# A change to a kernel

A Trainium2 kernel in raw Bass. Each change is traced through the code before it is run; then its result is given, and at the end why.

## The inputs

From the reference program:

~~~python
kernel_name = 'mk_macaron_d2_jaxref_r8_87f0fd'
~~~

The reference program's inputs, by name, type and shape:

~~~text
L0_attn_x: float32 [8, 256, 128]
L0_attn_ocr_context: float32 [4, 256, 128]
L0_attn_Wq: float32 [128, 128]
L0_attn_bq: float32 [128]
L0_attn_Wk: float32 [128, 128]
L0_attn_bk: float32 [128]
L0_attn_Wv: float32 [128, 128]
L0_attn_bv: float32 [128]
L0_attn_Wo: float32 [128, 128]
L0_attn_bo: float32 [128]
L0_attn_ocr_bias: float32 [128]
L0_ffn_Win: float32 [128, 64]
L0_ffn_bin_: float32 [64]
L0_ffn_W1: float32 [64, 16]
L0_ffn_b1: float32 [64, 16]
L0_ffn_W2: float32 [64, 16]
L0_ffn_b2: float32 [64]
L0_ffn_Wout: float32 [64, 128]
L0_ffn_bout: float32 [128]
L1_attn_W_dq: float32 [64, 128]
L1_attn_W_uq: float32 [128, 64]
L1_attn_W_dkv: float32 [64, 128]
L1_attn_W_uk: float32 [128, 64]
L1_attn_W_uv: float32 [128, 64]
L1_attn_W_o: float32 [128, 128]
L1_ffn_w_gate: float32 [352, 128]
L1_ffn_w_up: float32 [352, 128]
L1_ffn_w_down: float32 [128, 352]
~~~

## The kernel

This version passes the check below. Parts that the changes do not touch are left out, as marked.

~~~python
import numpy as np
import concourse.bass as bass
from concourse import mybir
from contextlib import ExitStack
B, S, D = 8, 256, 128
P = 128
H, HD = 16, 8
NT = B * S // P
M, INNER = 64, 16
KVL, QL = 64, 64
FI = 352
BLK = 16
NPART = 3
NQK = NPART * NPART * HD
NST = NQK + NPART
EPS = 1e-5
BAND = 2
BAND_UNIT = 10.0
QSCALE = BAND_UNIT / HD ** 0.5
HH = H // 2
HA = 6
NEG = -1e30
# ... lines 23 to 25 left out
PACKED = [("bin2", 1), ("w1", INNER), ("b1", INNER), ("w2", INNER), ("b2", 1), ("win", M), ("wout", D), ("bout", D),
# ... lines 27 to 30 left out
def build(nc, A, out_d):
# ... lines 32 to 35 left out
    def sem(name):
        if name not in sems:
            sems[name] = ctx.enter_context(nc.semaphore(name))
        return sems[name]
    with ctx:
# ... lines 41 to 43 left out
        bank = [psum[:, i] for i in range(8)]
        x = sb("x", [P, NT, D])
        ident = sb("ident", [P, P])
        identb = sb("identb", [P, P], bf16)
        bandm = sb("bandm", [P, P + BAND], bf16)
        bandm2 = sb("bandm2", [P, P + BAND], bf16)
        maskqk = sb("maskqk", [P, P], bf16)
        maskkq = sb("maskkq", [P, P], bf16)
        mhalf = sb("mhalf", [P, 4])
        band_f = sb("band_f", [P, P + 2 * BAND])
        mask_f = sb("mask_f", [P, P])
        mask_f2 = sb("mask_f2", [P, P])
# ... lines 56 to 68 left out
        wuk, wuv, lwoT, wdn = (packed(pk, PACKED, k) for k in ("wuk", "wuv", "lwoT", "wdn"))
# ... lines 70 to 77 left out
        wgn = sb("wgn", [P, 3, D])
        wun = sb("wun", [P, 3, D])
        wgT = sb("wgT", [D, FI])
        wuT = sb("wuT", [D, FI])
        wdT = sb("wdT", [P, 3, D])
# ... lines 83 to 100 left out
        v_b = two("v_b", [P, 2, H, 32])
        qst = [sb(f"qst{i}", [NST, HH, S], bf16) for i in range(4)]
        kst = [sb(f"kst{i}", [NST, HH, S], bf16) for i in range(4)]
# ... lines 104 to 107 left out
        nmp = two("nmp", [P, NPART, 32])
# ... lines 109 to 112 left out
        o_sb = two("o_sb", [P, 2, H, HD])
        oT = sb("oT", [D, 2, P])
        def quant_buffers(tag, width):
            return {k: sb(f"{tag}_{k}", [P, width]) for k in "vptq"} | \
                   {k: sb(f"{tag}_{k}", [P, width // BLK]) for k in ("am", "sc", "rr", "rs")}
        hbuf = quant_buffers("hb", 2 * FI)
        xbuf = quant_buffers("xb", 2 * D)
        fx_q = two("fx_q", [P, 2 * D])
        fxT = two("fxT", [D, 2 * P])
        sg = sb("sg", [P, 2, FI])
        hh = sb("hh", [P, 2, FI])
        hq = two("hq", [P, 2, FI])
# ... lines 125 to 130 left out
        def step(eng, which, ph, k):
            for name, v in ph["entry"].get((which, k), []):
                eng.wait_ge(sem(name), v)
            if which in ph:
                ph[which](eng, k + ph["first"], k % 2, lambda lag: 0 <= k - lag < ph["n"])
        def loop(eng, which, ph, lo, hi):
            if which in ph:
                with eng.Fori(lo // 2, hi // 2) as i:
                    ph[which](eng, 2 * i + ph["first"], 0, lambda lag: True)
                    ph[which](eng, 2 * i + (ph["first"] + 1), 1, lambda lag: True)
# ... lines 141 to 163 left out
        def ln_pool(pool, nu, par, nt):
            pool.wait_ge(sem("ln_veps"), nu + 1)
            nc.gpsimd.tensor_tensor(rstd[par][:, 0:nt], veps[par][:, 0:nt], mhalf[:, 0:nt], ALU.pow).then_inc(sem("ln_rstd"), 1)
        def xT_pe(pe, nu, tu, par):
            pe.wait_ge(sem("ln_xn"), nu + 1)
            wait(pe, "xT_copied", tu)
            for t in range(4):
                last = nc.tensor.transpose(bank[0][:, t * P:(t + 1) * P], xn[par][:, t], ident[:])
            last.then_inc(sem("xT_ps"), 1)
        def xT_act(act, tu, par, reader, count):
            act.wait_ge(sem("xT_ps"), tu + 1)
            wait(act, reader, count)
            nc.scalar.activation(xT[par][:], bank[0], ACT.Copy).then_inc(sem("xT_copied"), 1)
# ... lines 177 to 183 stand in the diff
                pe.wait_ge(sem("xT_copied"), u + (tu0 - f0) + 1)
                wait(pe, "f_s", u)
                nc.tensor.matmul(bank[1][0:M, 0:256], win[:], xT[par][:, 0:256], start=True, stop=True)
                nc.tensor.matmul(bank[1][M:P, 0:256], win[:], xT[par][:, 256:512], start=True, stop=True).then_inc(sem("f_sps"), 1)
            def pe_g(pe, u, par, js):
                if js[0] == 0:
                    wait(pe, "f_g", u - 1)
                for j in js:
                    if j < HA:
                        pe.wait_ge(sem("f_ha"), u * HA + (j + 1))
                    else:
                        pe.wait_ge(sem("f_hd"), u * nd + (j - HA + 1))
# ... lines 196 to 206 left out
            def pe_body(pe, k, par, there):
                if there(0):
                    xT_pe(pe, k + (nu0 - f0), k + (tu0 - f0), par)
# ... lines 210 to 216 left out
            def act_body(act, k, par, there):
                if there(0):
                    u = k
                    xT_act(act, u + (tu0 - f0), par, "f_sps", u - 1)
# ... lines 221 to 225 left out
                    for j in range(HA):
# ... lines 227 to 232 left out
            def dve_body(dve, k, par, there):
                if there(0):
                    nu = k + (nu0 - f0)
                    ln_stats(dve, nu, par, 4 * (k - f0), 4, x_ready(k - f0))
                if there(1):
                    u = k - 1
                    dve.wait_ge(sem("f_s"), u + 1)
                    wait(dve, "f_gps", u - 1)
# ... lines 241 to 246 stand in the diff
                    u = k - 2
                    dve.wait_ge(sem("f_ops"), u + 1)
                    dve.wait_ge(sem("f_xb"), u + 1)
                    xs = tiles(4 * (u - f0), 4).rearrange("p (a t) d -> p a (t d)", a=2)
                    nc.vector.scalar_tensor_tensor(xs, psum[:, 4 + 2 * par:6 + 2 * par, 0:2 * P], 0.5, xs, ALU.mult, ALU.add).then_inc(sem("f_x"), 1)
            def pool_body(pool, k, par, there):
# ... lines 253 to 258 stand in the diff
            p0, l0 = 4 * inst, inst == 0
            wq, wk, wv = (wqT, wkT, wvT) if l0 else (wq1, wk1, wv1)
            def pe_qkv(pe, u, par):
                pe.wait_ge(sem("xT_copied"), u + (tu0 - p0) + 1)
                wait(pe, "p_qf", u - 1)
# ... lines 264 to 269 left out
                last.then_inc(sem("p_vps"), 1)
            def saved(eng, u):
                wait(eng, f"p_dram{u % 2}", NSAVE * (u // 2 + 1))
            def act_first(act, u, par, which, tag):
                act.wait_ge(sem(f"p_{tag}ps"), u + 1)
# ... lines 275 to 277 left out
                ps = bank[(4 if which else 2) + par]
                if not l0:
                    how = dict(func=ACT.Copy)
# ... lines 281 to 284 left out
                nc.scalar.activation(qk_f[which][par][:], ps.rearrange("p (e t) -> p e t", e=2), **how)
                nc.scalar.activation(parts[which][par][:, :, 0], ps.rearrange("p (e t) -> p e t", e=2), **how).then_inc(sem(f"p_{tag}f"), 1)
            def act_second(act, u, par, which, tag):
                act.wait_ge(sem(f"p_{tag}r"), u + 1)
                nc.scalar.activation(parts[which][par][:, :, 1], qk_r[which][:], ACT.Copy).then_inc(sem(f"p_{tag}2"), 1)
# ... lines 290 to 293 left out
            def split_second(eng, ops, u, par, which, tag):
                eng.wait_ge(sem(f"p_{tag}2"), u + 1)
                ops.tensor_tensor(parts[which][par][:, :, 2], qk_r[which][:], parts[which][par][:, :, 1], ALU.subtract).then_inc(sem(f"p_{tag}parts"), 1)
            def sp_save(sp, u, par):
                sp.wait_ge(sem("p_qparts"), u + 1)
                sp.wait_ge(sem("p_kparts"), u + 1)
                for e in range(2):
                    el = bass.ds(2 * (u - p0) + e, 1)
                    for j in range(NPART):
                        sp.dma_start(q_dram[inst, el, :, j].rearrange("a i d h t -> (a d h) i t"), parts[0][par][:, e]).then_inc(sem(f"p_dram{par}"), 16)
                    sp.dma_start(k_dram[inst, el].rearrange("a j d h t -> (a d h) j t"), parts[1][par][:, e]).then_inc(sem(f"p_dram{par}"), 16)
            def dve_v(dve, u, par):
                dve.wait_ge(sem("p_vps"), u + 1)
                for t in range(4):
                    dst = v_all[:, bass.ds(4 * (u - p0) + t, 1)].rearrange("p a h d -> p (a h) d")
                    src = bank[1][:, t * P:(t + 1) * P].rearrange("p (h d) -> p h d", h=H)
                    if l0:
                        last = nc.vector.tensor_tensor(dst, src, bv[:].rearrange("p (h d) -> p h d", h=H), ALU.add)
                    else:
# ... lines 313 to 353 stand in the diff
        NROW = 16 * NPART
        def attn_phase(inst):
            l0 = inst == 0
            q0 = 4 * inst
            b0 = 8 * inst
            def heads(slot):
                return HH * (slot % 2)
            def sp_stack(sp, qd, slot):
                bpar = slot // 2
                el = bass.ds(2 * (qd - q0) + bpar, 1)
                wait(sp, "a_pv", PR * 4 * qd + PR * (slot - 3))
                hs = slice(heads(slot), heads(slot) + HH)
                sp.dma_start(qst[slot][0:NQK], q_dram[inst, el, :, :, :, hs].rearrange("a i j d h t -> (a i j d) h t")).then_inc(sem(f"a_stack{slot}"), 16)
                for i in range(NPART):
                    r = slice(i * NPART * HD, (i + 1) * NPART * HD)
                    sp.dma_start(kst[slot][r], k_dram[inst, el, :, :, hs].rearrange("a j d h t -> (a j d) h t")).then_inc(sem(f"a_stack{slot}"), 16)
            def pool_vb(pool, qd, bpar):
                wait(pool, "a_pv", PR * 4 * qd + PR * (2 * bpar - 2))
                nc.gpsimd.tensor_copy(v_b[bpar][:, :, :, 0:HD], v_all[:, bass.ds(4 * (qd - q0) + 2 * bpar, 2)]).then_inc(sem("a_vb"), 1)
            def sp_rows(sp, qd, slot):
                sp.wait_ge(sem("a_nTc"), 4 * qd + (slot + 1))
                for i in range(NPART):
                    sp.dma_start(qst[slot][NQK + i:NQK + i + 1].rearrange("o h (t q) -> o h t q", q=P),
                                 nmT[slot % 2][32 * i:32 * i + 2 * HH, :]).then_inc(sem(f"a_row{slot}"), 16)
            def pe_scores(pe, qd, slot, p):
                if p == 0:
                    pe.wait_ge(sem(f"a_stack{slot}"), NSTACK * (qd + 1))
                for e in range(2):
                    h = 2 * p + e
                    wait(pe, "a_max", HH * 4 * qd + (HH * slot + h - 1))
                    ps = bank[e]
                    q, k = qst[slot][0:NQK, h], kst[slot][0:NQK, h]
                    if l0:
                        nc.tensor.matmul(ps[:, 0:S], q[:, 0:P], k[:, 0:S], start=True, stop=True)
                        last = nc.tensor.matmul(ps[:, S:2 * S], q[:, P:S], k[:, 0:S], start=True, stop=True)
                    else:
                        nc.tensor.matmul(ps[:, 0:P], q[:, 0:P], k[:, 0:P], start=True, stop=False)
                        nc.tensor.matmul(ps[:, 0:P], identb[:], maskqk[:], start=False, stop=True)
                        nc.tensor.matmul(ps[:, P:2 * P], q[:, P:S], k[:, 0:P], start=True, stop=True)
                        nc.tensor.matmul(ps[:, 2 * P:3 * P], q[:, P:S], k[:, P:S], start=True, stop=False)
                        last = nc.tensor.matmul(ps[:, 2 * P:3 * P], identb[:], maskqk[:], start=False, stop=True)
                    last.then_inc(sem("a_s"), 1)
            def pe_shifted(pe, qd, slot, p):
                if p == 0:
                    pe.wait_ge(sem(f"a_row{slot}"), NROW * (qd + 1))
                wait(pe, "a_exp", PR * 4 * qd + (PR * slot + p - 1))
                for e in range(2):
                    h = 2 * p + e
                    ps = bank[4 + 2 * (p % 2) + e]
                    q, k = qst[slot][:, h], kst[slot][:, h]
                    if l0:
                        nc.tensor.matmul(ps[:, 0:P + BAND], k[:, 0:P], q[:, 0:P + BAND], start=True, stop=False)
                        nc.tensor.matmul(ps[:, 0:P + BAND], identb[:], bandm[:], start=False, stop=True)
                        nc.tensor.matmul(ps[:, P + BAND:S], k[:, 0:P], q[:, P + BAND:S], start=True, stop=True)
                        nc.tensor.matmul(ps[:, S:S + P - BAND], k[:, P:S], q[:, 0:P - BAND], start=True, stop=True)
                        nc.tensor.matmul(ps[:, S + P - BAND:2 * S], k[:, P:S], q[:, P - BAND:S], start=True, stop=False)
                        last = nc.tensor.matmul(ps[:, S + P - BAND:2 * S], identb[:], bandm2[:], start=False, stop=True)
                    else:
                        nc.tensor.matmul(ps[:, 0:P], k[:, 0:P], q[:, 0:P], start=True, stop=False)
                        nc.tensor.matmul(ps[:, 0:P], identb[:], maskkq[:], start=False, stop=True)
                        nc.tensor.matmul(ps[:, P:S], k[:, 0:P], q[:, P:S], start=True, stop=True)
                        nc.tensor.matmul(ps[:, S:S + P], k[:, P:S], q[:, P:S], start=True, stop=False)
                        last = nc.tensor.matmul(ps[:, S:S + P], identb[:], maskkq[:], start=False, stop=True)
                last.then_inc(sem("a_t"), 1)
            def pe_values(pe, qd, slot, p):
# ... lines 419 to 422 left out
                pe.wait_ge(sem("a_exp"), PR * 4 * qd + (PR * slot + p + 1))
                for e in range(2):
                    h = 2 * p + e
                    out = bank[2][32 * (h % 4):32 * (h % 4) + 32, (h // 4) * S:(h // 4 + 1) * S]
                    v = v_b[bpar][:, :, heads(slot) + h]
# ... lines 428 to 433 left out
            def pe_ouT(pe, qd, slot):
                pe.wait_ge(sem("a_ou"), 4 * qd + (slot + 1))
                wait(pe, "a_o", 4 * qd + slot)
                if l0:
                    wait(pe, "a_y", 2 * qd + slot // 2)
# ... lines 439 to 442 left out
            def pe_maxT(pe, qd, slot):
# ... lines 444 to 446 left out
                if l0 and slot % 2 == 0:
                    wait(pe, "a_y", 2 * qd + (slot // 2) - 1)
                nc.tensor.transpose(bank[3][0:NPART * 32, 0:P], nmp[slot % 2][:].rearrange("p i r -> p (i r)"), ident[:]).then_inc(sem("a_nT"), 1)
# ... lines 450 to 459 left out
            def act_exp(act, qd, slot, p):
                act.wait_ge(sem("a_t"), PR * 4 * qd + (PR * slot + p + 1))
                wait(act, "a_pv", PR * 4 * qd + (PR * (slot - 1) + p + 1))
                w = 2 * S if l0 else S + P
                scale = 1.0 / BAND_UNIT if l0 else 1.0 / HD ** 0.5
                nc.scalar.activation(pexp[p][:, :, 0:w], psum[:, 4 + 2 * (p % 2):6 + 2 * (p % 2), 0:w], ACT.Exp, scale=scale).then_inc(sem("a_exp"), 1)
            def act_maxT(act, qd, slot):
                act.wait_ge(sem("a_nT"), 4 * qd + (slot + 1))
                wait(act, f"a_row{(slot - 2) % 4}", NROW * (qd + (1 if slot >= 2 else 0)))
                nc.scalar.activation(nmT[slot % 2][:], bank[3][0:NPART * 32, 0:P], ACT.Copy).then_inc(sem("a_nTc"), 1)
            def act_ou(act, qd, slot):
                act.wait_ge(sem("a_pv"), PR * 4 * qd + PR * (slot + 1))
                wait(act, "a_ouT", 4 * qd + (slot - 1))
                nc.scalar.activation(ou[slot % 2][:].rearrange("p g t q -> p (g t q)"), bank[2], ACT.Copy).then_inc(sem("a_ou"), 1)
            def act_oT(act, qd, bpar):
                act.wait_ge(sem("a_oT"), 2 * qd + (bpar + 1))
                wait(act, "a_yps", 2 * qd + bpar)
                nc.scalar.activation(oT[:].rearrange("d t q -> d (t q)"), bank[3][:, 0:2 * P], ACT.Copy).then_inc(sem("a_oTc"), 1)
# ... lines 478 to 487 left out
            def dve_split(dve, qd, slot):
# ... lines 489 to 504 left out
                nc.vector.tensor_copy(nmp[slot % 2][:, :, 0:2 * HH], nmb[:]).then_inc(sem("a_nmp"), 1)
            def dve_norm(dve, qd, slot):
# ... lines 507 to 509 left out
                ps = bank[3].rearrange("p (t h r) -> p t h r", t=2, h=HH)
                nc.vector.reciprocal(rsum[:], ps[:, :, :, HD:HD + 1]).then_inc(sem("a_rs"), 1)
# ... lines 512 to 517 left out
                nc.vector.tensor_tensor(o_sb[slot // 2][:, :, heads(slot):heads(slot) + HH], ps[:, :, :, 0:HD],
                                        rsum[:].to_broadcast([P, 2, HH, HD]), ALU.mult).then_inc(sem("a_o"), 1)
            def dve_y(dve, qd, bpar):
                dve.wait_ge(sem("a_yps"), 2 * qd + (bpar + 1))
                xs = tiles(4 * (qd - q0) + 2 * bpar, 2)
                nc.vector.tensor_tensor(xs, bank[3][:, 0:2 * P].rearrange("p (t d) -> p t d", t=2), xs, ALU.add).then_inc(sem("a_y"), 1)
# ... lines 524 to 529 left out
            def unit(eng, which, qd, slot, has_prev, has_1, has_2, has_3):
# ... lines 531 to 533 left out
                if which == "sp":
# ... lines 535 to 546 left out
                for p in range(PR):
                    if which == "pe":
# ... lines 549 to 553 left out
                        elif has_prev:
                            pe_values(eng, *prev, PR - 1)
# ... lines 556 to 584 left out
            def prefetch(eng, which):
                if which == "sp":
                    eng.wait_ge(sem("p_dram0"), NSAVE * (2 * inst + 1))
                    for slot in range(3):
                        sp_stack(eng, q0, slot)
            def front(eng, which):
                for name, v in {"pe": [("p_v", 4 * inst + 4), ("p_qf", 4 * inst + 4), ("p_kf", 4 * inst + 4)],
                                "pool": [("p_v", 4 * inst + 4)],
                                "sp": [("p_dram0", NSAVE * (2 * inst + 2)), ("p_dram1", NSAVE * (2 * inst + 2))]}.get(which, []):
                    eng.wait_ge(sem(name), v)
                for slot in range(2):
                    if which == "pe":
                        for p in range(PR):
                            pe_scores(eng, q0, slot, p)
                    if which == "dve":
                        for p in range(PR):
                            dve_max(eng, q0, slot, p)
                        dve_split(eng, q0, slot)
                if which == "sp":
                    sp_rows(eng, q0, 0)
                if which == "pe":
                    pe_maxT(eng, q0, 0)
                if which == "act":
# ... lines 608 to 617 stand in the diff
                        for slot in range(4):
                            unit(eng, which, i, slot, True, True, True, True)
                else:
# ... lines 621 to 633 stand in the diff
                    if which == "pe":
                        pe_oT(eng, q0 + 3, 1)
                        pe_y(eng, q0 + 3, 1)
                    if which == "act":
                        act_oT(eng, q0 + 3, 1)
                    if which == "dve":
                        dve_y(eng, q0 + 3, 1)
                elif which == "pool":
                    pool_x(eng, q0 + 3, 1)
            return dict(prefetch=prefetch, front=front, quad=quad, back=back)
        STEPS = 9
        def quant_step(dve, n, src, width, bf, tag, count):
            nb = width // BLK
            def blocks(t):
                return t.rearrange("p (b k) -> p b k", k=BLK)
            am, sc, rr, rs = (bf[k][:, 0:nb] for k in ("am", "sc", "rr", "rs"))
            v, p, t, q = (bf[k][:, 0:width] for k in "vptq")
            if n == 1:
                wait(dve, f"{tag}s", count - 1)
            if n > 0:
                dve.wait_ge(sem(f"{tag}{n - 1}"), count)
            if n == 0:
                ins = nc.vector.tensor_reduce(am, blocks(src), AX.X, ALU.max, apply_absolute_value=True)
            elif n == 1:
                ins = nc.vector.tensor_scalar(sc, am, 1.0 / 6.0, 1e-12, ALU.mult, ALU.max)
            elif n == 2:
                ins = nc.vector.reciprocal(rr, sc)
            elif n == 3:
                ins = nc.vector.tensor_scalar(rs, rr, TIE_DOWN, None, ALU.mult)
            elif n == 4:
                return
            elif n == 5:
                ins = nc.vector.tensor_scalar(p.bitcast(i32), v.bitcast(i32), EXP_BITS, None, ALU.bitwise_and)
            elif n == 6:
                ins = nc.vector.tensor_scalar(p, p, 1.0, None, ALU.max)
            elif n == 7:
                ins = nc.vector.scalar_tensor_tensor(t, p, ROUND, v, ALU.mult, ALU.add)
            else:
                ins = nc.vector.scalar_tensor_tensor(q, p, -ROUND, t, ALU.mult, ALU.add)
            ins.then_inc(sem(f"{tag}{n}"), 1)
        def quant_v_pool(pool, src, width, bf, tag, count):
            nb = width // BLK
            pool.wait_ge(sem(f"{tag}3"), count)
            nc.gpsimd.tensor_tensor(bf["v"][:, 0:width].rearrange("p (b k) -> p b k", k=BLK), src.rearrange("p (b k) -> p b k", k=BLK),
                                    bf["rs"][:, 0:nb].unsqueeze(2).to_broadcast([P, nb, BLK]), ALU.mult).then_inc(sem(f"{tag}4"), 1)
        def quant_pool(pool, dst, width, bf, tag, count, readers):
            nb = width // BLK
            pool.wait_ge(sem(f"{tag}8"), count)
            for name, v in readers:
                wait(pool, name, v)
            nc.gpsimd.tensor_tensor(dst.rearrange("p (b k) -> p b k", k=BLK), bf["q"][:, 0:width].rearrange("p (b k) -> p b k", k=BLK),
                                    bf["sc"][:, 0:nb].unsqueeze(2).to_broadcast([P, nb, BLK]), ALU.mult).then_inc(sem(f"{tag}s"), 1)
        KB = (P, P, FI - 2 * P)
        def fp4_phase(inst, nu0, x_ready, entry):
            d0 = 8 * inst
            def pe_f(pe, u, par):
                pe.wait_ge(sem("xqs"), u + 1)
                wait(pe, "d_xT", u)
                for t in range(2):
                    last = nc.tensor.transpose(bank[0][:, t * P:(t + 1) * P], fx_q[par][:, t * D:(t + 1) * D], ident[:])
                last.then_inc(sem("d_xTps"), 1)
                pe.wait_ge(sem("d_xT"), u + 1)
                for t in range(2):
                    wait(pe, "d_sg", 2 * u + t - 1)
                    nc.tensor.matmul(bank[1 + t][:, 0:FI], fxT[par][:, t * P:(t + 1) * P], wgT[:], start=True, stop=True).then_inc(sem("d_gps"), 1)
                    wait(pe, "d_h", 2 * u + t - 1)
                    nc.tensor.matmul(bank[3 + t][:, 0:FI], fxT[par][:, t * P:(t + 1) * P], wuT[:], start=True, stop=True).then_inc(sem("d_ups"), 1)
            def pe_o(pe, u, par):
                pe.wait_ge(sem("hqs"), u + NW + 1)
                wait(pe, "d_hT", u)
                for c in range(3):
                    for t in range(2):
                        out = bank[5 + c // 2][0:KB[c], (c % 2) * 2 * P + t * P:(c % 2) * 2 * P + (t + 1) * P]
                        last = nc.tensor.transpose(out, hq[par][:, t, c * P:c * P + KB[c]], ident[:])
# ... lines 708 to 710 left out
                for t in range(2):
                    for c in range(3):
                        last = nc.tensor.matmul(bank[7][:, t * P:(t + 1) * P], hT[par][0:KB[c], c, t * P:(t + 1) * P], wdT[0:KB[c], c],
                                                start=(c == 0), stop=(c == 2))
                last.then_inc(sem("d_ops"), 1)
            def act_f(act, u, par):
                act.wait_ge(sem("d_xTps"), u + 1)
                wait(act, "d_ups", 2 * u - 2)
                nc.scalar.activation(fxT[par][:], bank[0][:, 0:2 * P], ACT.Copy).then_inc(sem("d_xT"), 1)
                for t in range(2):
                    act.wait_ge(sem("d_gps"), 2 * u + (t + 1))
                    wait(act, "d_h", 2 * u + t - 1)
                    nc.scalar.activation(sg[:, t], bank[1 + t][:, 0:FI], ACT.Silu).then_inc(sem("d_sg"), 1)
            def act_o(act, u, par):
                act.wait_ge(sem("d_hTps"), u + 1)
                wait(act, "d_ops", u)
                nc.scalar.activation(hT[par][:, 0:2].rearrange("p c t -> p (c t)"), bank[5], ACT.Copy)
                nc.scalar.activation(hT[par][0:KB[2], 2], bank[6][0:KB[2], 0:2 * P], ACT.Copy).then_inc(sem("d_hT"), 1)
            def dve_body(dve, k, par, there):
                nu = k + (nu0 - d0)
                if there(0):
                    ln_stats(dve, nu, par, 2 * (k - d0), 2, x_ready(k - d0))
                if there(2):
                    u = k - 2
                    wait(dve, "hq4", u + NW)
                    for t in range(2):
                        dve.wait_ge(sem("d_sg"), 2 * u + (t + 1))
                        dve.wait_ge(sem("d_ups"), 2 * u + (t + 1))
                        nc.vector.tensor_tensor(hh[:, t], bank[3 + t][:, 0:FI], sg[:, t], ALU.mult).then_inc(sem("d_h"), 1)
# ... lines 740 to 744 left out
                for n in range(STEPS):
                    if there(2):
                        quant_step(dve, n, hh[:].rearrange("p t n -> p (t n)"), 2 * FI, hbuf, "hq", k - 2 + NW + 1)
                    if there(0):
                        quant_step(dve, n, xn[par][:, 0:2].rearrange("p t d -> p (t d)"), 2 * D, xbuf, "xq", k + 1)
# ... lines 750 to 754 left out
            def pool_body(pool, k, par, there):
                if there(0):
                    ln_pool(pool, k + (nu0 - d0), par, 2)
                if there(2):
                    quant_v_pool(pool, hh[:].rearrange("p t n -> p (t n)"), 2 * FI, hbuf, "hq", k - 2 + NW + 1)
                if there(0):
                    quant_v_pool(pool, xn[par][:, 0:2].rearrange("p t d -> p (t d)"), 2 * D, xbuf, "xq", k + 1)
                if there(2):
                    quant_pool(pool, hq[par][:].rearrange("p t n -> p (t n)"), 2 * FI, hbuf, "hq", k - 2 + NW + 1, [("d_hTps", k - 3)])
                if there(0):
                    quant_pool(pool, fx_q[par][:], 2 * D, xbuf, "xq", k + 1, [("d_xTps", k - 1)])
# ... lines 766 to 775 left out
            return dict(pe=pe_body, act=act_body, dve=dve_body, pool=pool_body, first=d0, n=8, entry=entry)
        NW = 3
        def by_width(t):
            return t[:].rearrange("j (h d) -> j d h", d=HD)
        products = [(wq1, wdq, by_width(wuqT), 0),
                    (wq1T, wuqT[:], by_width(wdq), 0),
                    (veff, wuv, lwoT, 0),
                    (keffT, wuk, wq1T[:], 2),
# ... lines 784 to 842 stand in the diff
                            {("pe", 1): [("d_sg", 16), ("d_h", 16)],
                             ("pe", 2): [("d_hT", 8), ("d_x", 8)]}, {})
        attn_b = attn_phase(1)
        fp4_b = fp4_phase(1, 24, lambda t: ("a_x", t + 1) if isinstance(t, int) and t < 2 else ("a_x", 8),
                          {("pe", 1): [("a_max", HH * 32), ("a_o", 32)]})
        def program(eng, which):
            def run(ph, lo, hi):
                for k in range(lo, hi):
                    step(eng, which, ph, k)
            def both(ph, lo, hi, then):
# ... lines 853 to 882 stand in the diff
            both(ffn_b, 4, 6, fp4_a)
            run(fp4_a, 2, 4)
            loop(eng, which, fp4_a, 4, 8)
# ... lines 886 to 910 stand in the diff
                sp.wait_ge(sem("d_x"), 8 + 2 * (c + 1))
                sp.dma_start(ov[:, 4 * c:4 * c + 4], x[:, 4 * c:4 * c + 4]).then_inc(sem("out"), 16)
            sp.wait_ge(sem("out"), 4 * 16)
# ... lines 914 to 962 stand in the diff
            for j in range(INNER):
                last = v.tensor_scalar(dw2[:, j], ident[:], w2[:, j:j + 1], None, ALU.mult)
            v.tensor_tensor(w2b1[:], w2[:], b1[:], ALU.mult).then_inc(sem("c_v"), 1)
            dve.wait_ge(sem("c_v"), 1)
            v.tensor_reduce(b2s[:], w2b1[:, HA:INNER], AX.X, ALU.add).then_inc(sem("c_v"), 1)
# ... lines 968 to 970 left out
        @block.scalar
        def _(act):
            act.wait_ge(sem("c_small"), 1)
            program(act, "act")
# ... lines 975 to 981 stand in the diff
def pack(inputs):
    def two(a):
        return np.concatenate([a, a], axis=0)
    def by_width(a):
        return np.swapaxes(a.reshape(a.shape[:-1] + (H, HD)), -1, -2).reshape(a.shape)
# ... lines 987 to 989 left out
    have = dict(
# ... lines 991 to 995 left out
        wdn=g["L1_ffn_w_down"], wdq=g["L1_attn_W_dq"], wuqT=g["L1_attn_W_uq"].T, wdkv=g["L1_attn_W_dkv"])
    return (np.ascontiguousarray(np.concatenate([have[k] for k, _ in PACKED], axis=1)),
            np.ascontiguousarray(np.concatenate([have[k] for k, _ in PACKED64], axis=1)))
def kernel(**inputs):
    import concourse.bacc as bacc
    from concourse.bass_utils import run_bass_kernel_spmd as run
# ... lines 1002 to 1006 left out
    out_d = nc.dram_tensor("out_x", (B, S, D), mybir.dt.float32, kind="ExternalOutput").ap()
    build(nc, A, out_d)
    return run(nc, [arrays], core_ids=[0]).results[0]["out_x"]
~~~

## The check

Each version is built for the chip and then run in the instruction-level simulator with its race detector on. The run must end, and the outputs must be finite and agree with the reference within bounds. A version can fail by a data race, a semaphore race, a deadlock, NaN or inf, wrong values, a read of memory that it has not written, or a refusal by the build. The simulator fills memory that was never written with NaN and refuses most reads of bytes that still belong to an earlier tile.

## Change 1, to the kernel above

~~~diff
--- before.py
+++ after.py
@@ -177,7 +177,7 @@
         def bias_pool(pool, lo, nt, bias, ready, value, done):
             pool.wait_ge(sem(ready), value)
             nc.gpsimd.tensor_tensor(tiles(lo, nt), tiles(lo, nt), bias[:].unsqueeze(1).to_broadcast([P, nt, D]), ALU.add).then_inc(sem(done), 1)
-        def ffn_phase(inst, nu0, tu0, x_ready, entry):
+        def ffn_phase(inst, nu0, tu0, x_ready, entry, quantise={}):
             f0 = 4 * inst
             nd = INNER - HA
             def pe_s(pe, u, par):
@@ -241,6 +241,8 @@
                     for j in range(HA, INNER):
                         nc.vector.tensor_scalar(h_sb[1 - par][:, j], s_sb[1 - par][:], w1[:, j:j + 1], nb1[:, j:j + 1],
                                                 ALU.mult, ALU.max).then_inc(sem("f_hd"), 1)
+                        if u in quantise and j - HA < STEPS:
+                            weight_step(dve, quantise[u], j - HA)
                 if there(0):
                     ln_norm(dve, nu, par, 4 * (k - f0), 4, [("xT_ps", k + (tu0 - f0) - 1)])
                 if there(2):
@@ -253,6 +255,8 @@
                 if there(0):
                     ln_pool(pool, k + (nu0 - f0), par, 4)
                     bias_pool(pool, 4 * (k - f0), 4, hbout, "ln_xn", k + (nu0 - f0) + 1, "f_xb")
+                if there(1) and k - 1 in quantise:
+                    weight_pool(pool, quantise[k - 1])
             return dict(pe=pe_body, act=act_body, dve=dve_body, pool=pool_body, first=f0, n=4, entry=entry)
         NSAVE = 16 * 2 * (NPART + 1)
         def proj_phase(inst, nu0, tu0, x_ready, entry, prepare):
@@ -313,41 +317,45 @@
                         last = nc.vector.tensor_copy(dst, src)
                 last.then_inc(sem("p_v"), 1)
             def pe_body(pe, k, par, there):
-                if there(0):
-                    xT_pe(pe, k + (nu0 - p0), k + (tu0 - p0), par)
                 if there(1):
                     pe_qkv(pe, k - 1, 1 - par)
+                if there(0):
+                    xT_pe(pe, k + (nu0 - p0), k + (tu0 - p0), par)
                 for n in prepare.get(k - p0, []):
                     pe_prepare(pe, n)
             def act_body(act, k, par, there):
-                if there(0):
-                    xT_act(act, k + (tu0 - p0), par, "p_vps", k - 1)
                 if there(1):
                     act_first(act, k - 1, 1 - par, 0, "q")
                     act_first(act, k - 1, 1 - par, 1, "k")
+                if there(0):
+                    xT_act(act, k + (tu0 - p0), par, "p_vps", k - 1)
+                for n in prepare.get(k - p0, []):
+                    act_prepared(act, n)
+                if there(1):
                     act_second(act, k - 1, 1 - par, 0, "q")
                     act_second(act, k - 1, 1 - par, 1, "k")
-                for n in prepare.get(k - p0, []):
-                    act_prepared(act, n)
             def dve_body(dve, k, par, there):
                 if there(0):
                     ln_stats(dve, k + (nu0 - p0), par, 4 * (k - p0), 4, x_ready(k - p0))
+                if there(2):
+                    split_second(dve, nc.vector, k - 2, par, 1, "k")
+                if there(0):
                     ln_norm(dve, k + (nu0 - p0), par, 4 * (k - p0), 4, [("xT_ps", k + (tu0 - p0) - 1)])
                 if there(1):
                     split_first(dve, nc.vector, k - 1, 1 - par, 1, "k")
                     dve_v(dve, k - 1, 1 - par)
-                    split_second(dve, nc.vector, k - 1, 1 - par, 1, "k")
             def pool_body(pool, k, par, there):
+                if there(2):
+                    split_second(pool, nc.gpsimd, k - 2, par, 0, "q")
                 if there(0):
                     ln_pool(pool, k + (nu0 - p0), par, 4)
                 if there(1):
                     split_first(pool, nc.gpsimd, k - 1, 1 - par, 0, "q")
-                    split_second(pool, nc.gpsimd, k - 1, 1 - par, 0, "q")
                 if l0 and there(0):
                     bias_pool(pool, 4 * (k - p0), 4, bo, "ln_xn", k + (nu0 - p0) + 1, "p_xb")
             def sp_body(sp, k, par, there):
-                if there(1):
-                    sp_save(sp, k - 1, 1 - par)
+                if there(2):
+                    sp_save(sp, k - 2, par)
             return dict(pe=pe_body, act=act_body, dve=dve_body, pool=pool_body, sp=sp_body, first=p0, n=4, entry=entry)
         PR = HH // 2
         NSTACK = 16 * (1 + NPART)
@@ -608,10 +616,9 @@
                     act_maxT(eng, q0, 0)
                 if which == "pool":
                     pool_vb(eng, q0, 0)
-            def quad(eng, which, n, beside=lambda slot: None):
+            def quad(eng, which, n, beside):
                 if n == 0:
                     for slot in range(4):
-                        beside(slot)
                         unit(eng, which, q0, slot, slot > 0, True, True, True)
                 elif n == 1:
                     with eng.Fori(q0 + 1, q0 + 3) as i:
@@ -621,13 +628,12 @@
                     for slot in range(4):
                         beside(slot)
                         unit(eng, which, q0 + 3, slot, True, slot < 3, slot < 2, slot < 1)
-            def back(eng, which, beside=lambda: None):
+            def back(eng, which):
                 if which == "pe":
                     pe_values(eng, *last, PR - 1)
                     pe_ouT(eng, *last)
                 if which == "act":
                     act_ou(eng, *last)
-                beside()
                 if which == "dve":
                     dve_norm(eng, *last)
                 if l0:
@@ -784,59 +790,99 @@
                     (wk1, wdkv, keffT[:], 4),
                     (wv1, wdkv, veff[:], 3)]
         def pe_prepare(pe, n):
+            if n >= len(products):
+                return pe_transpose(pe, n)
             dst, lhsT, rhs, needs = products[n]
             wait(pe, "c_pc", max(needs, n - 1))
             nc.tensor.matmul(bank[6 + n % 2][0:dst.shape[0], 0:D], lhsT, rhs, start=True, stop=True).then_inc(sem("c_pe"), 1)
         def act_prepared(act, n):
+            act.wait_ge(sem("c_pe"), n + 1)
+            if n >= len(products):
+                return act_transposed(act, n)
             dst = products[n][0]
-            act.wait_ge(sem("c_pe"), n + 1)
             nc.scalar.activation(dst[:], bank[6 + n % 2][0:dst.shape[0], 0:D], ACT.Copy).then_inc(sem("c_pc"), 1)
         weights = ((wgn[:].rearrange("p c k -> p (c k)"), 3 * D), (wun[:].rearrange("p c k -> p (c k)"), 3 * D), (wdn[:], FI))
-        def quantise_weight(eng, which, c):
+        def weight_step(dve, c, n):
             src, width = weights[c]
-            if which == "dve":
-                for n in range(STEPS):
-                    quant_step(eng, n, src, width, hbuf, "hq", c + 1)
+            if n == 0:
+                dve.wait_ge(sem("in_w"), NLOAD)
+            quant_step(dve, n, src, width, hbuf, "hq", c + 1)
+        def weight_pool(pool, c):
+            src, width = weights[c]
+            quant_v_pool(pool, src, width, hbuf, "hq", c + 1)
+            quant_pool(pool, src, width, hbuf, "hq", c + 1, [])
+        def pe_transpose(pe, n):
+            c = n - len(products)
+            pe.wait_ge(sem("hqs"), c + 1)
+            pe.wait_ge(sem("c_pc"), n - 1)
+            out = bank[6 + n % 2]
+            for b in range(3):
+                if c < 2:
+                    last = nc.tensor.transpose(out[:, b * P:b * P + KB[b]], (wgn, wun)[c][0:KB[b], b], ident[0:KB[b], 0:KB[b]])
+                else:
+                    last = nc.tensor.transpose(out[0:KB[b], b * P:(b + 1) * P], wdn[:, b * P:b * P + KB[b]], ident[:])
+            last.then_inc(sem("c_pe"), 1)
+        def act_transposed(act, n):
+            c = n - len(products)
+            ps = bank[6 + n % 2]
+            if c < 2:
+                nc.scalar.activation((wgT, wuT)[c][:], ps[:, 0:FI], ACT.Copy).then_inc(sem("c_pc"), 1)
+            else:
+                nc.scalar.activation(wdT[:, 0:2].rearrange("p c d -> p (c d)"), ps[:, 0:2 * D], ACT.Copy)
+                nc.scalar.activation(wdT[0:KB[2], 2], ps[0:KB[2], 2 * D:3 * D], ACT.Copy).then_inc(sem("c_pc"), 1)
+        def masks(eng, which):
+            g, v = nc.gpsimd, nc.vector
             if which == "pool":
-                quant_v_pool(eng, src, width, hbuf, "hq", c + 1)
-                quant_pool(eng, src, width, hbuf, "hq", c + 1, [])
-        def transpose_weights(eng, which):
-            n = len(products)
-            if which == "pe":
-                for b, (w, out) in enumerate(((wgn, bank[5]), (wun, bank[6]))):
-                    eng.wait_ge(sem("hqs"), b + 1)
-                    for c in range(3):
-                        last = nc.tensor.transpose(out[:, c * P:c * P + KB[c]], w[0:KB[c], c], ident[0:KB[c], 0:KB[c]])
-                    last.then_inc(sem("c_pe"), 1)
-                eng.wait_ge(sem("hqs"), 3)
-                for c in range(3):
-                    last = nc.tensor.transpose(bank[7][0:KB[c], c * P:(c + 1) * P], wdn[:, c * P:c * P + KB[c]], ident[:])
-                last.then_inc(sem("c_pe"), 1)
-            if which == "act":
-                for b, (dst, out) in enumerate(((wgT, bank[5]), (wuT, bank[6]))):
-                    eng.wait_ge(sem("c_pe"), n + b + 1)
-                    nc.scalar.activation(dst[:], out[:, 0:FI], ACT.Copy).then_inc(sem("c_pc"), 1)
-                eng.wait_ge(sem("c_pe"), n + 3)
-                nc.scalar.activation(wdT[:, 0:2].rearrange("p c d -> p (c d)"), bank[7][:, 0:2 * D], ACT.Copy)
-                nc.scalar.activation(wdT[0:KB[2], 2], bank[7][0:KB[2], 2 * D:3 * D], ACT.Copy).then_inc(sem("c_pc"), 1)
+                g.memset(mask_f[:], 0.0).then_inc(sem("c_m"), 1)
+                g.memset(band_f[:], 1.0).then_inc(sem("c_b"), 1)
+                eng.wait_ge(sem("c_m"), 1)
+                g.affine_select(out=mask_f2[:], in_=mask_f[:], compare_op=ALU.is_ge, fill=NEG, base=0,
+                                pattern=[[1, P]], channel_multiplier=-1).then_inc(sem("c_m"), 1)
+                eng.wait_ge(sem("c_m"), 2)
+                g.affine_select(out=mask_f[:], in_=mask_f[:], compare_op=ALU.is_ge, fill=NEG, base=0,
+                                pattern=[[-1, P]], channel_multiplier=1).then_inc(sem("c_m"), 1)
+                eng.wait_ge(sem("c_b"), 1)
+                g.affine_select(out=band_f[:], in_=band_f[:], compare_op=ALU.is_ge, fill=0.0, base=0,
+                                pattern=[[1, P + 2 * BAND]], channel_multiplier=-1).then_inc(sem("c_b"), 1)
+                eng.wait_ge(sem("c_b"), 2)
+                g.affine_select(out=band_f[:], in_=band_f[:], compare_op=ALU.is_ge, fill=0.0, base=2 * BAND,
+                                pattern=[[-1, P + 2 * BAND]], channel_multiplier=1).then_inc(sem("c_b"), 1)
+                for i in range(2):
+                    g.memset(v_b[i][:, :, :, HD:HD + 1], 1.0)
+                    g.memset(v_b[i][:, :, :, HD + 1:], 0.0)
+                    g.memset(nmp[i][:], 0.0)
+                for i in range(4):
+                    last = g.memset(kst[i][:], 1.0)
+                last.then_inc(sem("c_const"), 1)
+            if which == "sp":
+                eng.wait_ge(sem("c_const"), 1)
         def biases(eng, which):
             if which != "sp":
                 eng.wait_ge(sem("in_w"), NLOAD)
             if which == "dve":
+                eng.wait_ge(sem("c_b"), 3)
+                eng.wait_ge(sem("c_m"), 3)
+                nc.vector.tensor_copy(identb[:], ident[:])
+                nc.vector.tensor_copy(maskqk[:], mask_f[:])
+                nc.vector.tensor_copy(maskkq[:], mask_f2[:])
+                nc.vector.tensor_copy(bandm[:], band_f[:, BAND:P + 2 * BAND])
+                nc.vector.tensor_copy(bandm2[:], band_f[:, 0:P + BAND]).then_inc(sem("c_masks"), 1)
                 nc.vector.tensor_tensor(bqs[:], bq[:], ocr[:], ALU.add).then_inc(sem("c_q"), 1)
                 eng.wait_ge(sem("c_q"), 1)
                 nc.vector.tensor_scalar(bqs[:], bqs[:], QSCALE, None, ALU.mult).then_inc(sem("c_q"), 1)
             if which == "act":
                 eng.wait_ge(sem("c_q"), 2)
-        ffn_a = ffn_phase(0, 0, 0, lambda t: ("in_x", 4 * 16), {})
+            if which == "pe":
+                eng.wait_ge(sem("c_masks"), 1)
+        ffn_a = ffn_phase(0, 0, 0, lambda t: (f"in_x{t}", 16), {}, {1: 0, 2: 1, 3: 2})
         proj_a = proj_phase(0, 4, 4, lambda t: ("f_x", t + 1),
                             {("pe", 1): [("f_x", 3)],
                              ("pe", 2): [("f_x", 4)]},
-                            {2: (0, 1), 3: (2, 3), 4: (4, 5)})
+                            {2: (0, 1, 2), 3: (3, 4, 5), 4: (6, 7, 8)})
         attn_a = attn_phase(0)
         ffn_b = ffn_phase(1, 8, 8, lambda t: ("a_y", 2 * (t + 1)),
                           {("pe", 0): [("a_max", HH * 16)],
-                           ("pe", 1): [("a_y", 8), ("c_pc", len(products) + 3)]})
+                           ("pe", 1): [("a_y", 8), ("c_pc", len(products) + 3), ("a_exp", PR * 16)]})
         fp4_a = fp4_phase(0, 12, lambda t: ("f_x", 5) if isinstance(t, int) and t < 2 else ("f_x", 8),
                           {("pe", 1): [("f_x", 8)]})
         proj_b = proj_phase(1, 20, 12, lambda t: ("d_x", 2 * (t + 1)),
@@ -853,30 +899,26 @@
                 for k in range(lo, hi):
                     step(eng, which, ph, k)
                     step(eng, which, then, k - lo)
-            def first_weights(slot):
-                if slot >= 2:
-                    quantise_weight(eng, which, slot - 2)
-            def last_weight(slot):
-                if slot == 1:
-                    quantise_weight(eng, which, 2)
+            def next_ffn(slot):
                 if slot == 3 and which in ("dve", "pool"):
                     step(eng, which, ffn_b, 0)
             def next_fp4(slot):
                 if slot == 3:
                     step(eng, which, fp4_b, 0)
-            def attention(at, first, third, behind=lambda: None):
+            def attention(at, beside):
                 at["front"](eng, which)
-                at["quad"](eng, which, 0, first)
-                at["quad"](eng, which, 1)
-                at["quad"](eng, which, 3, third)
-                at["back"](eng, which, behind)
-            run(ffn_a, 0, 4)
+                for n in (0, 1, 3):
+                    at["quad"](eng, which, n, beside)
+                at["back"](eng, which)
+            run(ffn_a, 0, 1)
+            masks(eng, which)
+            run(ffn_a, 1, 4)
             biases(eng, which)
             both(ffn_a, 4, 6, proj_a)
             run(proj_a, 2, 4)
             attn_a["prefetch"](eng, which)
-            run(proj_a, 4, 5)
-            attention(attn_a, first_weights, last_weight, lambda: transpose_weights(eng, which))
+            run(proj_a, 4, 6)
+            attention(attn_a, next_ffn)
             if which in ("pe", "act"):
                 step(eng, which, ffn_b, 0)
             run(ffn_b, 1, 4)
@@ -886,25 +928,24 @@
             both(fp4_a, 8, 11, proj_b)
             run(proj_b, 3, 4)
             attn_b["prefetch"](eng, which)
-            run(proj_b, 4, 5)
-            attention(attn_b, lambda slot: None, next_fp4)
+            run(proj_b, 4, 6)
+            attention(attn_b, next_fp4)
             run(fp4_b, 1, 4)
             loop(eng, which, fp4_b, 4, 8)
             run(fp4_b, 8, 11)
         @block.sync
         def _(sp):
             xv = A["L0_attn_x"].rearrange("b (t p) d -> p (b t) d", p=P)
-            sp.dma_start(x[:, 0:4], xv[:, 0:4]).then_inc(sem("in_x"), 16)
+            sp.dma_start(x[:, 0:4], xv[:, 0:4]).then_inc(sem("in_x0"), 16)
             sp.dma_start(pk[:, 0:PK_FFN], A["packed"][:, 0:PK_FFN]).then_inc(sem("in_f"), 16)
             for c in range(1, 4):
-                sp.dma_start(x[:, 4 * c:4 * c + 4], xv[:, 4 * c:4 * c + 4]).then_inc(sem("in_x"), 16)
+                sp.dma_start(x[:, 4 * c:4 * c + 4], xv[:, 4 * c:4 * c + 4]).then_inc(sem(f"in_x{c}"), 16)
             sp.dma_start(pk[:, PK_FFN:], A["packed"][:, PK_FFN:]).then_inc(sem("in_w"), 16)
             sp.dma_start(pk64[:], A["packed64"]).then_inc(sem("in_w"), 16)
             sp.wait_ge(sem("c_wz"), 2)
             for dst, name in ((wgn, "L1_ffn_w_gate"), (wun, "L1_ffn_w_up")):
                 sp.dma_start(dst[:, 0:2], A[name][0:2 * P].rearrange("(c p) k -> p c k", p=P)).then_inc(sem("in_w"), 16)
                 sp.dma_start(dst[0:FI - 2 * P, 2], A[name][2 * P:FI]).then_inc(sem("in_w"), 16)
-            sp.wait_ge(sem("c_const"), 1)
             program(sp, "sp")
             ov = out_d.rearrange("b (t p) d -> p (b t) d", p=P)
             for c in range(4):
@@ -914,49 +955,21 @@
         NLOAD = 16 * (2 + 4)
         @block.gpsimd
         def _(pool):
-            nc.gpsimd.memset(wgn[:, 2], 0.0).then_inc(sem("c_wz"), 1)
-            nc.gpsimd.memset(wun[:, 2], 0.0).then_inc(sem("c_wz"), 1)
             g = nc.gpsimd
-            g.memset(ident[:], 0.0)
-            g.memset(mhalf[:], -0.5)
-            g.memset(band_f[:], 0.0)
-            g.memset(mask_f[:], 0.0).then_inc(sem("c_z"), 1)
+            g.memset(ident[:], 0.0).then_inc(sem("c_z"), 1)
             pool.wait_ge(sem("c_z"), 1)
             g.affine_select(out=ident[:], in_=ident[:], compare_op=ALU.not_equal, fill=1.0, base=0,
                             pattern=[[-1, P]], channel_multiplier=1).then_inc(sem("c_id"), 1)
-            g.affine_select(out=mask_f2[:], in_=mask_f[:], compare_op=ALU.is_ge, fill=NEG, base=0,
-                            pattern=[[1, P]], channel_multiplier=-1).then_inc(sem("c_m"), 1)
-            pool.wait_ge(sem("c_m"), 1)
-            g.affine_select(out=mask_f[:], in_=mask_f[:], compare_op=ALU.is_ge, fill=NEG, base=0,
-                            pattern=[[-1, P]], channel_multiplier=1).then_inc(sem("c_m"), 1)
-            g.memset(band_f[:], 1.0).then_inc(sem("c_b"), 1)
-            pool.wait_ge(sem("c_b"), 1)
-            g.affine_select(out=band_f[:], in_=band_f[:], compare_op=ALU.is_ge, fill=0.0, base=0,
-                            pattern=[[1, P + 2 * BAND]], channel_multiplier=-1).then_inc(sem("c_b"), 1)
-            pool.wait_ge(sem("c_b"), 2)
-            g.affine_select(out=band_f[:], in_=band_f[:], compare_op=ALU.is_ge, fill=0.0, base=2 * BAND,
-                            pattern=[[-1, P + 2 * BAND]], channel_multiplier=1).then_inc(sem("c_b"), 1)
-            for i in range(2):
-                g.memset(v_b[i][:, :, :, HD:HD + 1], 1.0)
-                g.memset(v_b[i][:, :, :, HD + 1:], 0.0)
-            for i in range(2):
-                g.memset(nmp[i][:], 0.0)
-            for i in range(4):
-                last = g.memset(kst[i][:], 1.0)
-            last.then_inc(sem("c_const"), 1)
+            g.memset(mhalf[:], -0.5).then_inc(sem("c_z"), 1)
+            g.memset(wgn[:, 2], 0.0).then_inc(sem("c_wz"), 1)
+            g.memset(wun[:, 2], 0.0).then_inc(sem("c_wz"), 1)
+            pool.wait_ge(sem("c_z"), 2)
             pool.wait_ge(sem("c_hb"), 1)
             program(pool, "pool")
         @block.vector
         def _(dve):
             v = nc.vector
-            dve.wait_ge(sem("c_b"), 3)
-            dve.wait_ge(sem("c_m"), 2)
             dve.wait_ge(sem("c_id"), 1)
-            v.tensor_copy(identb[:], ident[:])
-            v.tensor_copy(maskqk[:], mask_f[:])
-            v.tensor_copy(maskkq[:], mask_f2[:])
-            v.tensor_copy(bandm[:], band_f[:, BAND:P + 2 * BAND])
-            v.tensor_copy(bandm2[:], band_f[:, 0:P + BAND]).then_inc(sem("c_masks"), 1)
             dve.wait_ge(sem("in_f"), 16)
             v.tensor_scalar(nb1[:], b1[:], -1.0, None, ALU.mult)
             v.tensor_scalar(hbout[:], bout[:], 0.5, None, ALU.mult).then_inc(sem("c_hb"), 1)
@@ -975,7 +988,6 @@
         @block.tensor
         def _(pe):
             pe.wait_ge(sem("c_id"), 1)
-            pe.wait_ge(sem("c_masks"), 1)
             pe.wait_ge(sem("c_small"), 1)
             pe.wait_ge(sem("in_f"), 16)
             program(pe, "pe")
~~~

### Trace

1. The diff, hunk by hunk.
- `ffn_phase` gains the argument `quantise={}`.
- FFN `dve_body`: `weight_step(dve, quantise[u], j - HA)` goes inside the j loop, before `ln_norm`. It touches `hbuf`, `wgn`, `wun`, `wdn`, `hq0..hq8` and `hqs`.
- FFN `pool_body`: `weight_pool(pool, quantise[k - 1])` comes after `ln_pool` and `bias_pool`.
- `proj_phase`: PE and ACT orders are swapped, and `split_second` and `sp_save` move one step later (`qk_r`, `parts`, `p_*` semaphores).
- `quad` and `back`: `beside` is dropped for the first quad and for `back`.
- Preparation: weight transposes become products n = 6, 7, 8 in banks 6 and 7 (`c_pe`, `c_pc`). The masks are built in `masks`, and their copies are made in `biases` (`c_m`, `c_b`, `c_masks`).
- `ffn_a` gets `in_x{t}` and `{1: 0, 2: 1, 3: 2}`; `ffn_b` gains a wait on `a_exp`.
- `program`: `masks` sits after the first FFN step, and `proj_a` and `proj_b` run to 6.
- Engine blocks: four `in_x` semaphores, a shorter Pool start, and no early mask copies.

2. Loads. `x[:, 4c:4c+4]` now increments `in_x{c}` by 16, and `ffn_a` waits for 16 on `in_x{t}`, t = 0..3. Each semaphore has one DMA, so 16 means that DMA's full count. The Trainium skill's DMA page states that only the full 16 says the data has landed, and warns against two transfers in flight sharing a semaphore. The old shared wait asked for all 64, and the new one asks for the one chunk it needs. `in_w` still gathers 2 + 4 transfers, 96 = `NLOAD`, and is waited for in full. Closed.

3. Pool start. `ident` memset raises `c_z` to 1, Pool waits for 1, and the select follows. The `mhalf` memset is issued after that wait, so `c_z` = 1 can only be the first memset. `pool.wait_ge(sem("c_z"), 2)` precedes `ln_pool`'s read of `mhalf`. `c_wz` reaches 2 before SP loads `wgn` and `wun`. Closed.

4. Masks. `c_m`: memset gives 1; the `mask_f2` select waits for 1 and gives 2; the in-place `mask_f` select waits for 2 and gives 3. `c_b` goes 1, 2, 3 likewise. DVE waits for 3 on both in `biases`, and PE waits for `c_masks`. These instructions come after `ffn_a` step 0 on Pool and wait for nothing of DVE, so they complete. SP waits for `c_const`, from the last memset there. Closed.

5. FFN steps 0 and 1. Is the new work active? `quantise` has keys 1, 2, 3 and u = k − 1, so k = 0 has no u and k = 1 has u = 0, which is not a key. The DVE order is `ln_stats`, then the h loop, then `ln_norm`; Pool's is `ln_pool`, then `bias_pool`. Nothing new runs before k = 2.

6. FFN step 2 on DVE, k = 2, u = 1, c = 0. The order is:
- `ln_stats(dve, nu, ...)` with nu = 2, the stage ahead of `ln_pool`;
- for j = 6..15, one `h_sb` instruction, then `weight_step(dve, 0, j - 6)` for n = 0..8;
- then `if there(0): ln_norm(dve, nu, ...)`. `there(0)` holds, since 0 <= 2 < 4.

n = 0 waits for `in_w` 96, which arrives. n = 1, 2, 3 wait for `hq0`, `hq1`, `hq2` at 1, each from DVE's previous step. n = 4 waits for `hq3` >= 1 and returns with no instruction. n = 5 runs `dve.wait_ge(sem(f"{tag}{n - 1}"), count)`, that is `hq4` >= 1.

7. Who raises `hq4`? Only `quant_v_pool`, through `.then_inc(sem(f"{tag}4"), 1)`; DVE's own n = 4 returns without an increment. For count 1 the call is `weight_pool(pool, 0)`. `masks` and `biases` do not call it, and `fp4` phases, the other users of tag `hq`, come much later in every program and start at count `NW + 1`.

8. FFN step 2 on Pool. The order is `ln_pool(pool, 2, ...)`, then `bias_pool(pool, 8, 4, hbout, "ln_xn", 3, "f_xb")`, then `weight_pool(pool, 0)`. `ln_pool` waits for `ln_veps` >= 3, which the statistics of step 2 precede on DVE, so it passes. `bias_pool` begins with `pool.wait_ge(sem(ready), value)`, `ln_xn` >= 3.

9. Who raises `ln_xn` to 3? The bodies of `ln_stats` and `ln_norm` are left out. What is printed fixes the role: `xT_pe` waits for `ln_xn` and then transposes `xn[par]`; `ln_norm` receives the readers list `("xT_ps", ...)`, the transposes that must finish before `xn` is overwritten; and `rstd`, needed for normalising, exists only after `ln_pool`. The normalised `xn` and its count therefore come from `ln_norm`. Could one of the earlier calls have made `ln_xn` 3 already? Steps 0 and 1 give 2, and a value of 3 by then would let PE transpose `xn` of unit 2 before it was normalised.

10. The cycle. DVE stands at n = 5 waiting for `hq4` >= 1, ahead of `ln_norm(2)` in its stream. Pool stands in `bias_pool` waiting for `ln_xn` >= 3, ahead of `quant_v_pool`. Each engine has one in-order stream, and a wait holds all that follows it. Does some engine break the cycle? ACT and PE raise neither `hq4` nor `ln_xn`. The cycle holds whatever the timing.

11. Would k = 4 alone have been safe? There `there(0)` is false, so Pool goes straight to `weight_pool` for u = 3, c = 2. The deadlock belongs to k = 2 and 3, where both branches run. k = 2 meets it first.

12. Does something fail before step 2 of `ffn_a`? `quant_step` 0 reads `wgn` after `in_w` 96 and after `c_wz`, so the bytes are written. `hbuf` has no earlier user. The names `STEPS` and `weight_step` are bound before `program` runs, so the build's tracing does not fail on them. No new operand shape appears: the weight widths 384 and 352 fit `hbuf`'s 704, and the Pool multiplies are SBUF only.

13. Remaining places, briefly. In the projection, DVE's `split_second(k - 2)` reads `qk_r` before `split_first(k - 1)` overwrites it on the same engine, and `act_second(k - 2)` was issued in ACT's step k − 1. The transposes n = 6, 7, 8 use banks 6, 7, 6 and wait for `c_pc` >= n − 1, so each bank's previous evacuation is done. Neither is reached.

14. Weighing. One fault is certain on every schedule: the wait of weight step 5 for `hq4` against `bias_pool`'s wait for `ln_xn`, at step 2 of the first FFN. Its only unseen link is the `ln_xn` increment in `ln_norm`, which the readers and writers of `xn` pin down. The forecast is that the run stops there with DVE and Pool waiting on each other.

Verdict before the run: it deadlocks (chance of passing: 4 in 100).

### Result

The version deadlocked.

~~~text
DeadlockException: Deadlock detected!
simulate(): machine quiescent with 20 timeline(s) still parked — deadlock:
  core 0 I-1110: parked on SemWait { wait: SyncWait { sync_type: semaphore, id: 134, ant_name: Some("hq4"), wait_mode: sem_ge_imm, wait_value: Some(1), wait_reg: None }, receive_overhead_ns: 7 }
  core 0 I-3575: parked on SemWait { wait: SyncWait { sync_type: semaphore, id: 163, ant_name: Some("xT_ps"), wait_mode: sem_ge_imm, wait_value: Some(3), wait_reg: None }, receive_overhead_ns: 4 }
  core 0 I-4718: parked on SemWait { wait: SyncWait { sync_type: semaphore, id: 129, ant_name: Some("ln_xn"), wait_mode: sem_ge_imm, wait_value: Some(3), wait_reg: None }, receive_overhead_ns: 12 }
  core 0 I-581: parked on SemWait { wait: SyncWait { sync_type: semaphore, id: 129, ant_name: Some("ln_xn"), wait_mode: sem_ge_imm, wait_value: Some(3), wait_reg: None }, receive_overhead_ns: 35 }
[cut]
~~~

## Trying a fix

Steps 6 to 10 of the trace found this fault. I-1110, waiting for `hq4` at 1, is DVE at weight step 5; of the two waits for `ln_xn` at 3, one is likely Pool's in `bias_pool` and the other PE's in `xT_pe`. The message is cut.

~~~diff
--- before.py
+++ after.py
@@ -255,7 +255,8 @@
                 if there(0):
                     ln_pool(pool, k + (nu0 - f0), par, 4)
-                    bias_pool(pool, 4 * (k - f0), 4, hbout, "ln_xn", k + (nu0 - f0) + 1, "f_xb")
                 if there(1) and k - 1 in quantise:
                     weight_pool(pool, quantise[k - 1])
+                if there(0):
+                    bias_pool(pool, 4 * (k - f0), 4, hbout, "ln_xn", k + (nu0 - f0) + 1, "f_xb")
             return dict(pe=pe_body, act=act_body, dve=dve_body, pool=pool_body, first=f0, n=4, entry=entry)
         NSAVE = 16 * 2 * (NPART + 1)
~~~

Pool now raises `ln_rstd`, then answers `hq3` with `hq4` and `hq8` with `hqs`, and only then waits for `ln_xn`. DVE can finish the weight steps and reach `ln_norm`. The later `f_xb` is harmless, since DVE at step k needs only the count of step k - 2. Every count is unchanged. The main risk is a fault in the shifted projection or the weight transposes, which the run never reached; their printed counts add up. Chance of passing: 85 in 100.

The patched version passed the check.

The run confirms that the reordered Pool body frees the `hq4` wait and that the parts behind it pass; the patched version was not run on a chip. The patch cures the fault and keeps the whole change. In steps 2 and 3 the bias add now stands behind both weight multiplies, which gives up its earlier place. Moving DVE's weight steps behind `ln_norm` would be another place to mend. Naming the `ln_xn` waiters rests partly on left-out lines.

## Why change 1 failed

The deciding rule is one of order: a wait holds everything behind it in that engine's stream. The code supplies the two waits.

`bias_pool` stood after `ln_pool` in the earlier passing kernel too; there, no DVE step in the FFN waited for Pool's `hq4` ahead of `ln_norm`.

A chip would hang too: the debugging page of the Trainium skill names unsatisfiable semaphore waits as a cause of hangs.

The trace in hindsight. The forecast was right, and steps 6 to 10 decided it.

Step 9 rested on left-out bodies of `ln_stats` and `ln_norm`; the parked waits on `ln_xn` bear it out, and so does the pass of the patched version, which changed only the order in Pool's FFN body.

Step 13's count holds: the printed `products` has six entries, `wq1`, `wq1T`, `veff`, `keffT`, `wk1` and `wv1`, so the transposes are n = 6, 7, 8 in banks 6, 7, 6. The patched version ran through them and through the shifted projection, and passed.

To carry over. When work in which two engines answer each other is inserted into their streams, list for each engine the waits ahead of its next increment, and check that neither engine's answer stands behind a wait for something that the other issues only after its own wait for that answer, directly or through a third engine.
